# Top-two routed cross-attention followed by a gated FP4-weight MLP

A Trainium2 kernel in raw Bass, and a series of changes to it. Each change is traced through the code, then its result is given.

The kernel treats eight sequences in four chunks of two, and each chunk runs sixteen MLP steps over gate, up and down weights that were unpacked from 4-bit codes. While the MLP of one chunk runs, attention and the second normalisation of the next chunk's sequences are spread over the same steps, at places that `FIRST_STEPS` and `LATER_STEPS` name. TensorE makes the products and transposes, with `att_ps` shared by scores, probabilities, attention and the turned normalised rows; ScalarE and VectorE drain it, and Pool forms low parts, roots and, for every chunk but the last, the residual sum of the MLP. In those chunks the MLP result is turned in 32 by 32 blocks on VectorE, carried across partitions by transfers from the sync queue, added to `x_sb` and stored. All order between engines comes from counted semaphores written by hand.

## The inputs

The reference program's inputs, by name, type and shape:

~~~text
x: float32 [8, 256, 256]
ctx_2048: float32 [8, 64, 256]
itok_Sx4_0_63: int32 [256, 4]
g_xattn: float32 [1]
g_ffn: float32 [1]
L0_xattn_desc_router: float32 [64, 256]
L0_xattn_W_q: float32 [256, 256]
L0_xattn_b_q: float32 [256]
L0_ffn_gate_W_packed: int32 [2048, 128]
L0_ffn_gate_scales: float32 [2048, 8]
L0_ffn_up_W_packed: int32 [2048, 128]
L0_ffn_up_scales: float32 [2048, 8]
L0_ffn_down_W_packed: int32 [256, 1024]
L0_ffn_down_scales: float32 [256, 64]
~~~

## The kernel

This version passes the check below. Parts that the changes do not touch are left out, as marked.

~~~python
from contextlib import ExitStack
import concourse.bass as bass
from concourse import mybir
ALU = mybir.AluOpType
ACT = mybir.ActivationFunctionType
AXIS = mybir.AxisListType
F32 = mybir.dt.float32
F32R = mybir.dt.float32r
BF16 = mybir.dt.bfloat16
I32 = mybir.dt.int32
U32 = mybir.dt.uint32
U8 = mybir.dt.uint8
F8E5 = mybir.dt.float8e5
P = 128
LN_EPS = 1e-5
MASKED = -3.0e38
GELU_CUBIC = 0.044715
GELU_SCALE = 0.7978845608028654
MAGNITUDES = 0x0E0E0E0E
SIGNS = 0x80808080 - (1 << 32)
FP4_SHIFT = 16384.0
def build_program(
# ... lines 23 to 38 left out
):
    BATCH, SEQ, D = x.shape
    SETS = ctx_sets.shape[1]
    PICKS = token_sets.shape[1]
    MLP = gate_packed.shape[0]
    KT = D // P
    HALVES = SEQ // P
    CB = 2
    CHUNKS = BATCH // CB
    ST = SEQ
    TOK = CB * ST
    UNITS = MLP // P
    STEPS = CHUNKS * UNITS
    PAIRS = UNITS // 2
    SECTIONS = ((0, 1), (1, 2), (2, 4), (4, 6), (6, 8))
    BLK = 32
    SEGS = 6
    CODES = SEGS * P
    NB = 2 * P // BLK
    GU = 4 * P
    RING = 2
    BANKS = 4
    LAG = 2
    SCORE_SCALE = float(D) ** -0.5
    assert KT == 2 and HALVES == 2 and UNITS == 16 and P == HALVES * SETS and down_packed.shape[0] == D
    (TURN, STATS_1, SCORE, PICK, WEIGH, ATTEND, ADD, CENTER, SPLIT_HI, SPLIT_LO) = range(10)
    FIRST_STEPS = ((1, 1, 2, 3, 5, 6, 7, 9, 10, 10), (7, 8, 8, 9, 10, 11, 12, 14, 15, 15))
    LATER_STEPS = ((0, 0, 1, 2, 3, 4, 5, 7, 8, 8), (6, 6, 7, 8, 9, 10, 11, 13, 14, 14))
    OUT_TURN = (2, 3)
    OUT_ADD = (8, 10)
    BY_BLOCKS = CB
    SQ = 32
    GROUPS = P // SQ
    x_v = x.rearrange("b (p h) d -> p b (h d)", h=HALVES)
    out_v = out.rearrange("b (p h) d -> p b (h d)", h=HALVES)
    ctx_v = ctx_sets.rearrange("b n d -> n b d")
    packed_rows = [w.rearrange("(r p v) j -> p r (v j)", p=P, v=2) for w in (gate_packed, up_packed)]
    packed_down = down_packed.rearrange("(a h) (r j) -> h a r j", a=KT, j=P)
    scale_rows = [s.rearrange("(r p v) b -> p r (v b)", p=P, v=2) for s in (gate_scales, up_scales)]
    scale_down = down_scales.rearrange("(a h) b -> h a b", a=KT)
    with ExitStack() as stack:
        def sb(name, shape, dt=F32):
            return stack.enter_context(nc.sbuf_tensor(name, shape, dt))
        def psum(name, shape):
            return stack.enter_context(nc.psum_tensor(name, shape, F32))
        def sem(name):
            return stack.enter_context(nc.semaphore(name))
# ... lines 86 to 203 left out
        xt_hi_ready = sem("xt_hi_ready")
        xt_lo_ready = sem("xt_lo_ready")
        gate_done = sem("gate_done")
        up_done = sem("up_done")
        cubic_done = sem("cubic_done")
        tanh_done = sem("tanh_done")
        squared = sem("squared")
        gated = sem("gated")
        inter_done = sem("inter_done")
        inter_hi = sem("inter_hi")
        inter_lo = sem("inter_lo")
        down_done = sem("down_done")
        acc_copied = sem("acc_copied")
        out_turned = sem("out_turned")
        out_moved = [sem(f"out_moved{i}") for i in range(CB)]
        out_ready = sem("out_ready")
        last_down = sem("last_down")
        last_lo = sem("last_lo")
        def next_sequences(c, n, stage):
            steps = FIRST_STEPS if c == 0 else LATER_STEPS
            return [(c + 1) * CB + i for i in range(CB) if c + 1 < CHUNKS and n == steps[i][stage]]
        def tile_of(u):
            return 3 * (u // 2) + u % 2
        def down_tile_of(u):
            return 3 * (u // 2) + 2
        def tiles_after_gate(n):
            return [tile_of(n + 2)] if n > 1 and n + 2 < UNITS else []
        def tiles_after_up(n):
            return [down_tile_of(2)] if n == 2 else []
        def tiles_after_down(n):
            return [down_tile_of(n + 2)] if n % 2 == 1 and n > 1 and n + 2 < UNITS else []
        BANK, BEFORE, holder = {}, {}, {}
        def place(what, bank):
            BANK[what], BEFORE[what] = bank, holder.get(bank)
            holder[bank] = what
# ... lines 239 to 259 left out
        def bank_of(kind, i):
            if kind == "tile" and i in (3, 4):
                return acc_ps[:, i - 3, :]
            return ring_ps[:, BANK[kind, i], :]
        def normed_bank(b):
            return acc_ps[:, b, :] if b < CB else att_ps[:, b % CB, :]
        block = stack.enter_context(nc.Block())
        @block.sync
        def _(sp):
            def load_x(b0, b1, done):
                sp.dma_start(x_sb[:, b0:b1, :], x_v[:, b0:b1, :]).then_inc(done, 16)
            def load_rows(i, m, queue):
                r0, r1 = SECTIONS[i]
                queue.dma_start(packed[:, r0 // 2 % 2, r0 % 2:r0 % 2 + r1 - r0, m * 2 * P:(m + 1) * 2 * P],
                                packed_rows[m][:, r0:r1, :]).then_inc(packed_loaded[i], 16)
            def load_down(i):
                r0, r1 = SECTIONS[i]
                for a in range(KT):
                    at = (4 + a) * P
                    sp.dma_start(packed[:, r0 // 2 % 2, r0 % 2:r0 % 2 + r1 - r0, at:at + P],
                                 packed_down[:, a, r0:r1, :]).then_inc(packed_loaded[i], 16)
            def load_blocks(b):
                if b == BY_BLOCKS:
                    sp.wait_ge(scores_done, b - 1)
                else:
                    sp.wait_ge(x_t_copied, b)
                for k in range(KT):
                    for g in range(GROUPS):
                        at = k * P + g * SQ
                        sp.dma_start(x_t[g * SQ:(g + 1) * SQ, 0, k, :].rearrange("p (t c) -> p t c", c=SQ),
                                     x[b, :, at:at + SQ].rearrange("(t p) c -> p t c", p=SQ)).then_inc(blocks_loaded, 16)
            def load_ctx(b0, b1, done):
                for h in range(HALVES):
                    sp.dma_start(ctx_sb[h * SETS:(h + 1) * SETS, b0:b1, :], ctx_v[:, b0:b1, :]).then_inc(done, 16)
            load_x(0, 1, x_loaded[0])
            sp.dma_start(bq_sb[:, :], b_q.rearrange("(k p) -> p k", p=P),
# ... lines 296 to 302 left out
            for i in (1, 2):
                for m in range(2):
                    load_rows(i, m, sp)
                load_down(i)
            load_x(CB, 2 * CB, x_next_loaded)
            load_ctx(CB, BATCH, ctx_rest_loaded)
            load_blocks(BY_BLOCKS)
            for i in (3, 4):
                sp.wait_ge(compacted, 2 * (i - 2))
                for m in range(2):
                    load_rows(i, m, sp)
                load_down(i)
            load_x(2 * CB, BATCH, x_rest_loaded)
            def store(b):
                sp.wait_ge(out_ready, b + 1)
                sp.dma_start(out_v[:, b, :], x_sb[:, b, :]).then_inc(stored, 16)
            def move_out(b):
                sp.wait_ge(out_turned, b + 1)
                moved = out_tokens[b % CB].rearrange("p (ha g c) -> p ha g c", g=GROUPS, c=SQ)
                turned = out_blocks[b % CB].rearrange("p h a g c -> p (h a) g c")
                for g in range(GROUPS):
                    for t in range(GROUPS):
                        sp.dma_start(moved[t * SQ:(t + 1) * SQ, :, g, :],
                                     turned[g * SQ:(g + 1) * SQ, :, t, :]).then_inc(out_moved[b % CB], 16)
            for b in range(BY_BLOCKS + 1, 2 * CB + 1):
                load_blocks(b)
            for c in range(1, CHUNKS):
                if c + 1 < CHUNKS:
                    load_blocks((c + 1) * CB + 1)
                for i in range(CB):
                    move_out((c - 1) * CB + i)
                if c + 2 < CHUNKS:
                    load_blocks((c + 2) * CB)
                for i in range(CB):
                    store((c - 1) * CB + i)
            for b in range((CHUNKS - 1) * CB, BATCH):
                store(b)
            sp.wait_ge(stored, 16 * BATCH)
        @block.gpsimd
        def _(pool):
            pool.dma_start(tok_sb[:, :, :], token_sets.rearrange("(p h) k -> p h k", h=HALVES)).then_inc(tokens_loaded, 16)
            pool.memset(warm_src[:, :], 0.0).then_inc(warm_made, 1)
            pool.memset(ident[:, :], 0.0).then_inc(ident_made, 1)
            pool.iota(iota_i[:, :], [[1, SETS]], base=0, channel_multiplier=0).then_inc(iota_made, 1)
            pool.wait_ge(ident_made, 1)
            pool.affine_select(out=ident[:, :], in_=ident[:, :], compare_op=ALU.not_equal, fill=1.0, base=0,
                               pattern=[[-1, P]], channel_multiplier=1).then_inc(ident_made, 1)
            pool.memset(minus_half[:, :], -0.5).then_inc(minus_half_made, 1)
# ... lines 351 to 361 left out
            def root_2(b):
                pool.wait_ge(var_2_ready, b + 1)
                if b >= CB:
                    pool.wait_ge(normed_ready, HALVES * (b - CB + 1))
                pool.tensor_tensor(rstd_2[:, b % CB, :], var_2[:, b % CB, :], minus_half[:, :],
                                   ALU.pow).then_inc(rstd_2_ready, 1)
            def scale_rows_of(r, i):
                if r == 0 and i == 0:
                    pool.wait_ge(scales_loaded, 16 * 2)
                if i == 0:
                    pool.wait_ge(unpacked, r + 1)
                    if r >= 2:
                        pool.wait_ge(tile_turned, 3 * (r - 1))
                codes = code_bits[:, r % 2, :].bitcast(F8E5)[:, i * CODES:i * CODES + GU].rearrange(
                    "p (b k) -> p b k", k=BLK // 2)
# ... lines 377 to 380 left out
            def scale_down_of(r):
                if r == 0:
                    pool.wait_ge(down_scales_placed, 1)
                codes = code_bits[:, r % 2, :].bitcast(F8E5).rearrange("p (i w) -> p i w", i=2)[:, :, GU:CODES].rearrange(
                    "p i (b k) -> p i b k", k=BLK // 2)
                s = (scales_sb[:, r, 4:6, :].rearrange("p a b -> p (a b)").unsqueeze(1).unsqueeze(3)
                     .to_broadcast([P, 2, 2 * NB, BLK // 2]))
                pool.tensor_tensor(w_nat[:, r % 2, 2 * GU:3 * GU].rearrange("p (i b k) -> p i b k", i=2, k=BLK // 2),
                                   codes, s, ALU.mult).then_inc(scaled, 1)
            def low_part(s):
                pool.wait_ge(inter_hi, s + 1)
                if s >= RING:
                    pool.wait_ge(down_done, s - RING + 1)
                pool.tensor_tensor(act_lo[:, s % RING, :], act[:, s % RING, :],
                                   act_hi[:, s % RING, :].bitcast(F32), ALU.subtract).then_inc(inter_lo, 1)
            def add_output(b):
                pool.wait_ge(out_moved[b % CB], 16 * GROUPS * GROUPS * (b // CB + 1))
                pool.tensor_tensor(x_sb[:, b, :], out_tokens[b % CB], x_sb[:, b, :], ALU.add).then_inc(out_ready, 1)
            pool.wait_ge(small_loaded, 16)
            pool.tensor_copy(bq_wide[:, :, :], bq_sb[:, :].unsqueeze(2).to_broadcast([P, KT, P])).then_inc(bq_spread, 1)
            pool.wait_ge(mask_made, 1)
            pool.tensor_tensor(hits[:, 0:2], hits[:, 0:2], hits[:, 2:4], ALU.add).then_inc(mask_made, 1)
            pool.wait_ge(mask_made, 2)
            pool.tensor_tensor(allowed[:, :, :], hits[:, 0], hits[:, 1], ALU.add).then_inc(mask_made, 1)
            root_1(0)
            root_1(1)
            scale_rows_of(0, 0)
# ... lines 408 to 416 left out
            for c in range(CHUNKS):
                for n in range(UNITS):
                    s = c * UNITS + n
                    if c == 0 and n % 2 == 1 and n > 1 and (n + 3) // 2 < PAIRS:
                        for i in range(2):
                            scale_rows_of((n + 3) // 2, i)
                    if s >= 1:
                        low_part(s - 1)
                    for b in next_sequences(c, n, STATS_1):
                        root_1(b)
                    for b in next_sequences(c, n, ADD):
                        root_2(b)
                    if c == 0 and n % 2 == 0 and 2 <= n and n // 2 + 1 < PAIRS:
                        scale_down_of(n // 2 + 1)
                    if c > 0 and n in OUT_ADD:
                        add_output((c - 1) * CB + OUT_ADD.index(n))
        @block.scalar
        def _(sc):
            sc.dma_start(wq_sb[:, :, :], w_q.rearrange("(k p) d -> p k d", p=P)).then_inc(wq_loaded, 16)
            sc.dma_start(router_sb[:, :], router).then_inc(router_loaded, 16)
            sc.dma_start(packed[:, 0, 0:1, 2 * P:4 * P], packed_rows[1][:, 0:1, :]).then_inc(packed_loaded[0], 16)
            for m in range(2):
                sc.dma_start(scales_sb[:, :, 2 * m:2 * m + 2, :],
                             scale_rows[m].rearrange("p r (v b) -> p r v b", v=2)).then_inc(scales_loaded, 16)
            def compact(r):
                for i, (r0, _) in enumerate(SECTIONS):
                    if r == r0:
                        sc.wait_ge(packed_loaded[i], 16 * 4)
                if r >= 2:
                    sc.wait_ge(unpacked, r - 1)
                sc.activation(code_bytes[:, r % 2, 1, :].bitcast(U8),
                              packed[:, r // 2 % 2, r % 2, :].bitcast(U8).rearrange("p (j b) -> p j b", b=4)[:, :, 0],
                              ACT.Copy).then_inc(compacted, 1)
            def rows_high(u):
                sc.wait_ge(tile_turned, tile_of(u) + 1)
                sc.activation(w_hi[:, u, 0:GU], bank_of("tile", tile_of(u)), ACT.Copy,
                              scale=FP4_SHIFT).then_inc(rows_hi, 1)
            def down_tile_high(r):
                k = 3 * r + 2
                sc.wait_ge(tile_turned, k + 1)
                tile = bank_of("tile", k)
                sc.activation(w_hi[:, 2 * r:2 * r + 2, GU:CODES], tile.rearrange("p (v w) -> p v w", v=2),
                              ACT.Copy, scale=FP4_SHIFT).then_inc(down_hi, 1)
            def tile_high(k):
                r, t = divmod(k, 3)
                if t < 2:
                    rows_high(2 * r + t)
                else:
                    down_tile_high(r)
            def x_t_out(b):
                sc.wait_ge(x_turned, b + 1)
                sc.activation(x_t[:, b % CB, :, :], att_ps[:, b % CB, :].rearrange("p (k t) -> p k t", k=KT), ACT.Copy).then_inc(x_t_copied, 1)
            def lead_out(b):
                sc.wait_ge(lead_ready, b + 1)
                for k, factor in enumerate((-0.5, 0.5)):
                    i = sc.activation(lead_tanh[:, b % CB, :, k], lead[:, b % CB, :], ACT.Tanh, scale=factor)
                i.then_inc(lead_tanh_ready, 1)
            def probs_out(b):
                sc.wait_ge(probs_turned, b + 1)
                if b == 0:
                    sc.wait_ge(gates_ready, 2)
                if b < CB:
                    sc.activation(probs_t[0:SETS, b, :], acc_ps[0:SETS, b, ST:2 * ST], ACT.Copy,
                                  scale=half_gate[0:SETS, 0:1]).then_inc(probs_copied, 1)
                else:
                    sc.activation(probs_t[:, b % CB, 0:P], att_ps[:, b % CB, 0:P], ACT.Copy,
                                  scale=half_gate[:, 0:1]).then_inc(probs_copied, 1)
            def x_out(b):
                sc.wait_ge(normed_ready, HALVES * (b + 1))
                sc.activation(x_sb[:, b, :], att_ps[:, b % CB, :], ACT.Copy).then_inc(x_copied, 1)
            def normalise(b):
                q = b % CB
                sc.wait_ge(shift_2_ready, b - CB + 1)
                sc.wait_ge(ln2_turned, b - CB + 1)
                for h in range(HALVES):
                    sc.activation(normed[:, q, h, :].rearrange("p (i j) -> p i j", i=2),
                                  x_sb[:, b, h * D:(h + 1) * D].rearrange("p (j i) -> p i j", i=2), ACT.Identity,
                                  bias=shift_2[:, q, h:h + 1], scale=rstd_2[:, q, h:h + 1]).then_inc(normed_ready, 1)
            def ln2_high(b):
                sc.wait_ge(ln2_turned, b + 1)
                at = b % CB * ST
                sc.activation(xt_hi[:, b // CB % 2, :, at:at + ST], normed_bank(b).rearrange("p (k t) -> p k t", k=KT),
                              ACT.Copy).then_inc(xt_hi_ready, 1)
            def acc_out(c, slices):
                sc.wait_ge(down_done, UNITS * (c + 1))
                if c > 0:
                    sc.wait_ge(out_turned, CB * c)
                for a in slices:
                    sc.activation(out_t[:, a, :], acc_ps[:, a, :], ACT.Copy, scale=half_gate[:, 1:2]).then_inc(acc_copied, 1)
            def square(s):
                sc.wait_ge(gate_done, s + 1)
                if s >= RING:
                    sc.wait_ge(inter_lo, s - RING + 1)
                sc.activation(act[:, s % RING, :], bank_of("gate", s), ACT.Square).then_inc(squared, 1)
            def tanh(s):
                sc.wait_ge(cubic_done, s + 1)
                sc.activation(act[:, s % RING, :], act[:, s % RING, :], ACT.Tanh,
                              scale=GELU_SCALE * GELU_CUBIC).then_inc(tanh_done, 1)
            def high_part(s):
                sc.wait_ge(inter_done, s + 1)
                if s >= RING:
                    sc.wait_ge(down_done, s - RING + 1)
                sc.activation(act_hi[:, s % RING, :], act[:, s % RING, :], ACT.Copy).then_inc(inter_hi, 1)
# ... lines 520 to 553 left out
            tanh(1)
            for c in range(CHUNKS):
                for n in range(UNITS):
                    s = c * UNITS + n
                    if c == 0 and n > 0:
                        for k in tiles_after_down(n - 1):
                            tile_high(k)
                    for b in next_sequences(c, n, SPLIT_HI):
                        ln2_high(b)
                    for b in next_sequences(c, n, CENTER):
                        normalise(b)
                    if s >= 2:
                        square(s)
                    for b in next_sequences(c, n, ATTEND):
                        probs_out(b)
                    if c == 0:
                        for k in tiles_after_gate(n):
                            tile_high(k)
                    elif s >= 1:
                        high_part(s - 1)
                    if s >= 2:
                        tanh(s)
                    if c == 0 and s >= 1:
                        high_part(s - 1)
                    if c == 0:
                        for k in tiles_after_up(n):
                            tile_high(k)
                    for b in next_sequences(c, n, PICK):
                        lead_out(b)
                    if c == 0 and n % 2 == 1 and (n + 5) // 2 < PAIRS:
                        compact((n + 5) // 2)
                    if c > 0 and n == LAG - 1:
                        acc_out(c - 1, range(KT))
            s = STEPS - 1
            sc.wait_ge(down_done, s - RING + 1)
            for i in range(CB):
                sc.wait_ge(inter_done, s + 1 + i)
                half = slice(i * ST, (i + 1) * ST)
                sc.activation(act_hi[:, s % RING, half], act[:, s % RING, half], ACT.Copy).then_inc(inter_hi, 1)
        @block.vector
        def _(dve):
            reached = {}
            def mark(done, ins):
                assert done not in reached
                reached[done] = len(reached) + 1
                ins.then_inc(attn, 1)
            def after(done):
                dve.wait_ge(attn, reached[done])
            def half(b, h):
                return x_sb[:, b, h * D:(h + 1) * D]
            def turn_blocks(b):
                dve.wait_ge(blocks_loaded, 16 * KT * GROUPS * (b - BY_BLOCKS + 1))
                dve.wait_ge(scores_done, b)
                dve.transpose(x_t[:, 1, :, :].rearrange("p k t -> p (k t)"),
                              x_t[:, 0, :, :].rearrange("p k t -> p (k t)")).then_inc(x_t_copied, 1)
            def input_stats(b):
                if b < CB:
                    dve.wait_ge(x_loaded[b], 16)
                elif b == CB:
                    dve.wait_ge(x_next_loaded, 16)
                elif b == 2 * CB:
                    dve.wait_ge(x_rest_loaded, 16)
                for h in range(HALVES):
                    mark(("stats", b, h), dve.bn_stats(stats_1[:, b % CB, h, :], half(b, h)))
            def input_variance(b):
                for h in range(HALVES):
                    after(("stats", b, h))
                    mark(("moments", b, h), dve.bn_aggr(moments_1[:, b % CB, h, :], stats_1[:, b % CB, h, :]))
                after(("moments", b, HALVES - 1))
                dve.tensor_scalar(var_1[:, b % CB, :], moments_1[:, b % CB, :, 1], LN_EPS, None,
                                  ALU.add).then_inc(var_1_ready, 1)
            def read_scores(b):
                q = b % CB
# ... lines 627 to 638 left out
            def find_lead(b):
                q = b % CB
                after(("top8", b))
                dve.tensor_tensor(lead[:, q, :], top8[:, q, :, 1], top8[:, q, :, 0], ALU.subtract).then_inc(lead_ready, 1)
            def find_where(b):
                q = b % CB
                for h in range(HALVES):
                    i = dve.max_index(top8_at[:, q, h, :], top8[:, q, h, :], scores[:, q, h, :])
                mark(("top8_at", b), i)
                after(("top8_at", b))
                mark(("picked", b), dve.tensor_tensor(
                    picked[:, q], iota_i[:, :].unsqueeze(1).unsqueeze(1).to_broadcast([P, HALVES, 2, SETS]),
                    top8_at[:, q, :, 0:2].unsqueeze(3).to_broadcast([P, HALVES, 2, SETS]), ALU.is_equal))
            def weigh(b):
                q = b % CB
                dve.wait_ge(lead_tanh_ready, b + 1)
                after(("picked", b))
                mark(("weighed", b), dve.scalar_tensor_tensor(
                    picked[:, q], lead_tanh[:, q].unsqueeze(3).to_broadcast([P, HALVES, 2, SETS]), 1.0, picked[:, q],
                    ALU.add, ALU.mult))
                after(("weighed", b))
                dve.tensor_tensor(probs[:, q, :, :], picked[:, q, :, 0], picked[:, q, :, 1], ALU.add).then_inc(probs_ready, 1)
            def add_attention(b):
                dve.wait_ge(attended, b + 1)
                x_now = x_sb[:, b, :].rearrange("p (h d) -> p h d", h=HALVES)
                mark(("x_updated", b), dve.tensor_tensor(x_now, att_ps[:, :, 0:D], x_now, ALU.add))
# ... lines 665 to 673 left out
            def update_variance(b):
                q = b % CB
                for h in range(HALVES):
                    after(("stats_2", b, h))
                    mark(("moments_2", b, h), dve.bn_aggr(moments_2[:, q, h, :], stats_2[:, q, h, :]))
                after(("moments_2", b, HALVES - 1))
                dve.tensor_scalar(var_2[:, q, :], moments_2[:, q, :, 1], LN_EPS, None, ALU.add).then_inc(var_2_ready, 1)
            def normalise(b):
                q = b % CB
                dve.wait_ge(rstd_2_ready, b + 1)
                for h in range(HALVES):
                    dve.tensor_scalar(normed[:, q, h, :].rearrange("p (i j) -> p i j", i=2),
                                      att_ps[:, q, h * D:(h + 1) * D].rearrange("p (j i) -> p i j", i=2),
                                      moments_2[:, q, h, 0:1], rstd_2[:, q, h:h + 1],
                                      ALU.subtract, ALU.mult).then_inc(normed_ready, 1)
            def find_shift(b):
                q = b % CB
                dve.wait_ge(rstd_2_ready, b + 1)
                dve.scalar_tensor_tensor(shift_2[:, q, :], moments_2[:, q, :, 0], -1.0, rstd_2[:, q, :],
                                         ALU.mult, ALU.mult).then_inc(shift_2_ready, 1)
            def ln2_low(b):
                dve.wait_ge(xt_hi_ready, b + 1)
                at = b % CB * ST
                dve.tensor_tensor(xt_lo[:, b // CB % 2, :, at:at + ST],
                                  normed_bank(b).rearrange("p (k t) -> p k t", k=KT),
                                  xt_hi[:, b // CB % 2, :, at:at + ST].bitcast(F32), ALU.subtract).then_inc(xt_lo_ready, 1)
            def turn_output(b):
                dve.wait_ge(acc_copied, KT * (b // CB + 1))
                if b < CB:
                    dve.wait_ge(tile_turned, 3 * PAIRS)
                else:
                    dve.wait_ge(out_moved[b % CB], 16 * GROUPS * GROUPS * (b // CB))
                at = b % CB * ST
                dve.transpose(out_blocks[b % CB].rearrange("p h a g c -> p a h g c"),
                              out_t[:, :, at:at + ST].rearrange("p a (h g c) -> p a h g c", h=HALVES, c=SQ)
                              ).then_inc(out_turned, 1)
            def unpack(r, stage):
                both = code_bytes[:, r % 2, :, :].rearrange("p i w -> p (i w)")
                if stage == 0:
                    dve.wait_ge(compacted, r + 1)
                    dve.tensor_scalar(code_bytes[:, r % 2, 0, :], code_bytes[:, r % 2, 1, :], 4, None,
                                      ALU.logical_shift_left).then_inc(lined_up, 1)
                elif stage == 1:
                    dve.wait_ge(lined_up, 2 * r + 1)
                    if r > 0:
                        dve.wait_ge(unpacked, r)
                    dve.tensor_scalar(magnitudes[:, :], both, 3, MAGNITUDES, ALU.logical_shift_right,
                                      ALU.bitwise_and).then_inc(lined_up, 1)
                else:
                    dve.wait_ge(lined_up, 2 * r + 2)
                    if r >= 2:
                        dve.wait_ge(scaled, 3 * (r - 1))
                    dve.scalar_tensor_tensor(code_bits[:, r % 2, :], both, SIGNS, magnitudes[:, :], ALU.bitwise_and,
                                             ALU.bitwise_or).then_inc(unpacked, 1)
            def rows_low(u):
                dve.wait_ge(rows_hi, u + 1)
                dve.scalar_tensor_tensor(w_lo[:, u, 0:GU], bank_of("tile", tile_of(u)), FP4_SHIFT,
                                         w_hi[:, u, 0:GU].bitcast(F32), ALU.mult, ALU.subtract).then_inc(rows_lo, 1)
# ... lines 732 to 749 left out
            def gated_of(s):
                dve.wait_ge(tanh_done, s + 1)
                a = act[:, s % RING, :]
                dve.scalar_tensor_tensor(a, a, 1.0, bank_of("gate", s), ALU.add, ALU.mult).then_inc(gated, 1)
            def inter_of(s):
                dve.wait_ge(up_done, s + 1)
# ... lines 756 to 763 left out
            for e in range(KT):
                dve.tensor_scalar(wq_sb[:, e, :], wq_sb[:, e, :], wq_mean_neg[:, e:e + 1], None,
                                  ALU.add).then_inc(wq_centered, 1)
            dve.wait_ge(iota_made, 1)
            dve.wait_ge(tokens_loaded, 16)
# ... lines 769 to 821 left out
            for c in range(CHUNKS):
                for n in range(UNITS):
                    s = c * UNITS + n
                    if c == 0 and n > 0:
                        tiles_low(tiles_after_down(n - 1))
                    if s >= 2:
                        cubic(s)
                    if c == 0:
                        tiles_low(tiles_after_gate(n))
                    for b in next_sequences(c, n, PICK):
                        read_scores(b)
                        find_top(b)
                        find_lead(b)
                    for b in next_sequences(c, n, WEIGH):
                        find_where(b)
                    for b in next_sequences(c, n, SPLIT_LO):
                        ln2_low(b)
                    if s >= 2:
                        gated_of(s)
                    if 2 <= s < STEPS - 1:
                        inter_of(s)
                    if c == 0:
                        tiles_low(tiles_after_up(n))
                    for b in next_sequences(c, n, ADD):
                        add_attention(b)
                        update_stats(b)
                        update_variance(b)
                    for b in next_sequences(c, n, WEIGH):
                        weigh(b)
                    for b in next_sequences(c, n + 1, CENTER):
                        find_shift(b)
                    if c == 0 and n % 2 == 0 and n > 0 and n // 2 + 2 < PAIRS:
                        for stage in range(3):
                            unpack(n // 2 + 2, stage)
                    for b in next_sequences(c, n, TURN):
                        turn_blocks(b)
                    for b in next_sequences(c, n, STATS_1):
                        input_stats(b)
                        input_variance(b)
                    if c > 0 and n in OUT_TURN:
                        turn_output((c - 1) * CB + OUT_TURN.index(n))
            s = STEPS - 1
            dve.wait_ge(up_done, s + 1)
            dve.wait_ge(gated, s + 1)
            for i in range(CB):
                half = slice(i * ST, (i + 1) * ST)
                dve.tensor_tensor(act[:, s % RING, half], act[:, s % RING, half], bank_of("up", s)[:, half],
                                  ALU.mult).then_inc(inter_done, 1)
            dve.wait_ge(down_done, s - RING + 1)
            for i in range(CB):
                half = slice(i * ST, (i + 1) * ST)
                dve.wait_ge(inter_hi, s + 1 + i)
                dve.tensor_tensor(act_lo[:, s % RING, half], act[:, s % RING, half],
                                  act_hi[:, s % RING, half].bitcast(F32), ALU.subtract).then_inc(last_lo, 1)
            for i in range(CB):
                b = (CHUNKS - 1) * CB + i
                dve.wait_ge(last_down, i + 1)
                dve.scalar_tensor_tensor(x_sb[:, b, :], acc_ps[:, i, :], half_gate[:, 1:2], x_sb[:, b, :],
                                         ALU.mult, ALU.add).then_inc(out_ready, 1)
        @block.tensor
        def _(pe):
            def warm(times):
                for _ in range(times):
                    pe.matmul(ring_ps[:, 0, 0:2 * P], warm_src[:, 0:P], warm_src[:, :], start=True, stop=True)
# ... lines 886 to 901 left out
                for e in range(KT):
                    i = pe.matmul(acc_ps[:, 0, KT * SETS:(KT + 1) * SETS], bq_wide[:, e, :], router_t[:, e, :],
                                  start=(e == 0), stop=(e == KT - 1))
                i.then_inc(bias_done, 1)
            def attention_bank(b):
                pe.wait_ge(xt_lo_ready, b - CB + 1)
                pe.wait_ge(var_2_ready, b)
                if b < 2 * CB:
                    pe.wait_ge(x_copied, b - CB + 1)
            def turn_x(b):
                if b == 0:
                    pe.wait_ge(ident_made, 2)
                pe.wait_ge(x_loaded[b], 16)
                for h in range(HALVES):
                    for k in range(KT):
                        at = k * ST + h * P
                        i = pe.transpose(att_ps[:, b % CB, at:at + P],
                                         x_sb[:, b, h * D + k * P:h * D + (k + 1) * P], ident[:, :])
                i.then_inc(x_turned, 1)
            def score(b):
# ... lines 922 to 932 left out
            def add_x(b):
                pe.wait_ge(scores_read, b + 1)
                pe.matmul(att_ps[:, b % CB, :], ident[:, :], x_sb[:, b, :], start=True, stop=False)
# ... lines 936 to 946 left out
            def attend_first(b):
# ... lines 948 to 950 left out
                for h in range(HALVES):
                    i = pe.matmul(att_ps[:, b, h * D:(h + 1) * D], probs_t[0:SETS, b, h * P:(h + 1) * P],
                                  ctx_sb[0:SETS, b, :], start=False, stop=(h == HALVES - 1))
                i.then_inc(attended, 1)
            def attend(b):
                pe.wait_ge(probs_copied, b + 1)
                if b == CB:
                    pe.wait_ge(ctx_rest_loaded, 16 * HALVES)
                    pe.wait_ge(x_copied, CB)
                pe.wait_ge(xt_lo_ready, b)
                for h in range(HALVES):
                    sets = slice(h * SETS, (h + 1) * SETS)
                    i = pe.matmul(att_ps[:, h, 0:D], probs_t[sets, b % CB, 0:P], ctx_sb[sets, b, :], start=True, stop=True)
                i.then_inc(attended, 1)
            def turn_normed(b):
                for h in range(HALVES):
                    pe.wait_ge(normed_ready, HALVES * b + h + 1)
                    for k in range(KT):
                        at = k * ST + h * P
                        i = pe.transpose(normed_bank(b)[:, at:at + P], normed[:, b % CB, h, k * P:(k + 1) * P], ident[:, :])
                i.then_inc(ln2_turned, 1)
            def bank_free(kind, i):
# ... lines 973 to 984 left out
            def turn_tile(k):
                r, t = divmod(k, 3)
                pe.wait_ge(scaled, 3 * r + (2 if t < 2 else 3))
                bank_free("tile", k)
                for o in range(4):
                    if t < 2:
                        m, i2 = divmod(o, 2)
                        at = i2 * GU + (2 * m + t) * P
                    else:
                        at = 2 * GU + o * P
                    i = pe.transpose(bank_of("tile", k)[:, o * P:(o + 1) * P], w_nat[:, r % 2, at:at + P], ident[:, :])
                i.then_inc(tile_turned, 1)
            def project(c, n, m, into, tok=slice(0, TOK)):
                first, last = True, (KT - 1, 2)
# ... lines 999 to 1004 left out
            def gate(s):
# ... lines 1006 to 1008 left out
                elif n == 0:
                    pe.wait_ge(xt_lo_ready, CB * (c + 1))
                bank_free("gate", s)
                project(c, n, 0, bank_of("gate", s)).then_inc(gate_done, 1)
            def up(s):
                c, n = divmod(s, UNITS)
                bank_free("up", s)
                project(c, n, 1, bank_of("up", s)).then_inc(up_done, 1)
            def down(s):
# ... lines 1018 to 1023 left out
                if n == 0 and c > 0:
                    pe.wait_ge(acc_copied, KT * c)
                for part in range(3):
                    if part == 2:
# ... lines 1028 to 1034 left out
            def down_turned(s, seqs, parts):
                n = s % UNITS
                for part in parts:
                    for i in seqs:
                        for h in range(HALVES):
                            t = (i * HALVES + h) * P
                            lhs = act_lo if part == 2 else act_hi
                            wt = w_lo if part == 1 else w_hi
                            ins = pe.matmul(acc_ps[:, i, h * D:(h + 1) * D], lhs[:, s % RING, t:t + P], wt[:, n, GU:CODES],
                                            start=(n == 0 and part == 0 and h == 0),
                                            stop=(n == UNITS - 1 and part == 2 and h == HALVES - 1))
                return ins
            def down_last_chunk(s):
                pe.wait_ge(inter_hi, s + 1)
                if s % UNITS == 0:
                    pe.wait_ge(acc_copied, KT * (CHUNKS - 1))
                down_turned(s, range(CB), (0, 1))
                pe.wait_ge(inter_lo, s + 1)
                down_turned(s, range(CB), (2,)).then_inc(down_done, 1)
            def down_last_step():
                s = STEPS - 1
                for i in range(CB):
                    pe.wait_ge(inter_hi, s + 1 + i)
                    down_turned(s, (i,), (0, 1))
                    pe.wait_ge(last_lo, i + 1)
                    down_turned(s, (i,), (2,)).then_inc(last_down, 1)
            pe.wait_ge(warm_made, 1)
            warm(14)
            turn_x(0)
            turn_router()
            fold_router()
            fold_bias()
            score(0)
            turn_x(1)
            add_x(0)
            score(1)
# ... lines 1071 to 1080 left out
            first_half, second_half = slice(0, ST), slice(ST, TOK)
            pe.wait_ge(xt_lo_ready, 1)
            for kind, u in (("gate", 0), ("up", 0), ("gate", 1)):
                if kind == "gate":
# ... lines 1085 to 1088 left out
            turn_tile(3)
            pe.wait_ge(xt_lo_ready, 2)
            for kind, u, done in (("gate", 0, gate_done), ("up", 0, up_done), ("gate", 1, gate_done)):
                project(0, u, 0 if kind == "gate" else 1, bank_of(kind, u), second_half).then_inc(done, 1)
            turn_tile(4)
            up(1)
            for c in range(CHUNKS):
                for n in range(UNITS):
# ... lines 1097 to 1106 left out
                    if c == 0 and n >= 2:
                        for k in tiles_after_up(n):
                            turn_tile(k)
                    if LAG <= s < (CHUNKS - 1) * UNITS + LAG:
                        down(s - LAG)
                    elif s >= LAG:
                        down_last_chunk(s - LAG)
                    for b in next_sequences(c, n, SCORE):
                        score(b)
                    for b in next_sequences(c, n, ATTEND):
                        attend(b)
                    for b in next_sequences(c, n, CENTER):
                        turn_normed(b)
                    if c == 0:
                        for k in tiles_after_down(n):
                            turn_tile(k)
            for s in range(STEPS - LAG, STEPS - 1):
                down_last_chunk(s)
            down_last_step()
_INS = ["x", "ctx_2048", "itok_Sx4_0_63", "g_xattn", "g_ffn", "L0_xattn_desc_router", "L0_xattn_W_q", "L0_xattn_b_q",
        "L0_ffn_gate_W_packed", "L0_ffn_gate_scales", "L0_ffn_up_W_packed", "L0_ffn_up_scales",
        "L0_ffn_down_W_packed", "L0_ffn_down_scales"]
_OUTS = [((8, 256, 256), "float32")]
def kernel(**inputs):
    import numpy as _np
    import concourse.bacc as _bacc
# ... lines 1133 to 1136 left out
    for name in _INS:
        a = _np.ascontiguousarray(inputs[name])
        arrays[f"in_{name}_dram"] = a
        args.append(nc.dram_tensor(f"in_{name}_dram", a.shape, _mybir.dt.from_np(a.dtype), kind="ExternalInput").ap())
    for i, (shape, dtype) in enumerate(_OUTS):
        dt = _mybir.dt.from_np(_np.dtype(dtype))
        args.append(nc.dram_tensor(f"out_{i}_dram", shape, dt, kind="ExternalOutput").ap())
# ... lines 1144 to 1148 left out
~~~

## The check

Each version is built for the chip and then run in the instruction-level simulator with its race detector on. The run must end, and the outputs must be finite and agree with the reference within bounds. A version can fail by a data race (a PSUM bank conflict among them), a semaphore race, a deadlock, NaN or inf, wrong values, a read of memory that it has not written, or a refusal by the build. The simulator fills memory that was never written with NaN and refuses most reads of bytes that still belong to an earlier tile.

## Change 1, to the kernel above

~~~diff
--- before.py
+++ after.py
@@ -62,7 +62,7 @@
     SCORE_SCALE = float(D) ** -0.5
     assert KT == 2 and HALVES == 2 and UNITS == 16 and P == HALVES * SETS and down_packed.shape[0] == D
     (TURN, STATS_1, SCORE, PICK, WEIGH, ATTEND, ADD, CENTER, SPLIT_HI, SPLIT_LO) = range(10)
-    FIRST_STEPS = ((1, 1, 2, 3, 5, 6, 7, 9, 10, 10), (7, 8, 8, 9, 10, 11, 12, 14, 15, 15))
+    FIRST_STEPS = ((1, 1, 2, 3, 5, 6, 7, 8, 9, 10), (8, 9, 9, 10, 11, 12, 13, 14, 15, 15))
     LATER_STEPS = ((0, 0, 1, 2, 3, 4, 5, 7, 8, 8), (6, 6, 7, 8, 9, 10, 11, 13, 14, 14))
     OUT_TURN = (2, 3)
     OUT_ADD = (8, 10)
@@ -560,12 +560,8 @@
                             tile_high(k)
                     for b in next_sequences(c, n, SPLIT_HI):
                         ln2_high(b)
-                    for b in next_sequences(c, n, CENTER):
-                        normalise(b)
                     if s >= 2:
                         square(s)
-                    for b in next_sequences(c, n, ATTEND):
-                        probs_out(b)
                     if c == 0:
                         for k in tiles_after_gate(n):
                             tile_high(k)
@@ -580,6 +576,10 @@
                             tile_high(k)
                     for b in next_sequences(c, n, PICK):
                         lead_out(b)
+                    for b in next_sequences(c, n, ATTEND):
+                        probs_out(b)
+                    for b in next_sequences(c, n, CENTER):
+                        normalise(b)
                     if c == 0 and n % 2 == 1 and (n + 5) // 2 < PAIRS:
                         compact((n + 5) // 2)
                     if c > 0 and n == LAG - 1:
@@ -834,6 +834,8 @@
                         find_lead(b)
                     for b in next_sequences(c, n, WEIGH):
                         find_where(b)
+                    for b in next_sequences(c, n, CENTER):
+                        find_shift(b)
                     for b in next_sequences(c, n, SPLIT_LO):
                         ln2_low(b)
                     if s >= 2:
@@ -848,8 +850,6 @@
                         update_variance(b)
                     for b in next_sequences(c, n, WEIGH):
                         weigh(b)
-                    for b in next_sequences(c, n + 1, CENTER):
-                        find_shift(b)
                     if c == 0 and n % 2 == 0 and n > 0 and n // 2 + 2 < PAIRS:
                         for stage in range(3):
                             unpack(n // 2 + 2, stage)
~~~

The change moves `probs_out` and `normalise` behind `tanh` and `lead_out` in the ScalarE step, moves `find_shift` into the CENTER step itself, and shifts several `FIRST_STEPS` entries. Two things are to be checked: whether the waits linking `find_shift`, `normalise`, `turn_normed` and `ln2_high` form no cycle across the engines' orders, and whether `attend` and `attention_bank` still find `att_ps` drained under the new steps.

VectorE issues `find_shift(b)` behind `cubic(s)` and ahead of `gated_of(s)`. It waits for `rstd_2_ready`, raised by Pool's `root_2(b)` in the ADD step: 7 and 13 against CENTER 8 and 14 in `FIRST_STEPS`, 5 and 11 against 7 and 13 in `LATER_STEPS`. On ScalarE `normalise(b)` follows `tanh(s)`, whose `cubic_done` count comes from `cubic(s)`, ahead of `find_shift`. `turn_normed(b)` stands behind `down(s - LAG)` in TensorE's CENTER step, and `ln2_high(b)` comes one ScalarE step later. Every wait points to an earlier step or an earlier place in the same step, so no circle closes.

`attention_bank(3)` needs `var_2_ready` at 3, from `update_variance(2)` in step 7, and `xt_lo_ready` at 2, which TensorE already awaits ahead of the loop. SCORE is step 9, and `turn_normed(2)` touches only bank 0. `attend(3)` in step 12 waits for `xt_lo_ready` at 3, from `ln2_low(2)` in step 10, itself behind `xt_hi_ready`, and for `probs_copied` at 4. Both banks of `att_ps` are therefore drained before it writes them.

Verdict: it passes the check.

Result: the version passed the check.

## Change 2, on top of change 1

~~~diff
--- before.py
+++ after.py
@@ -215,7 +215,7 @@
         down_done = sem("down_done")
         acc_copied = sem("acc_copied")
         out_turned = sem("out_turned")
-        out_moved = [sem(f"out_moved{i}") for i in range(CB)]
+        out_moved = sem("out_moved")
         out_ready = sem("out_ready")
         last_down = sem("last_down")
         last_lo = sem("last_lo")
@@ -323,7 +323,7 @@
                 for g in range(GROUPS):
                     for t in range(GROUPS):
                         sp.dma_start(moved[t * SQ:(t + 1) * SQ, :, g, :],
-                                     turned[g * SQ:(g + 1) * SQ, :, t, :]).then_inc(out_moved[b % CB], 16)
+                                     turned[g * SQ:(g + 1) * SQ, :, t, :]).then_inc(out_moved, 16)
             for b in range(BY_BLOCKS + 1, 2 * CB + 1):
                 load_blocks(b)
             for c in range(1, CHUNKS):
@@ -394,7 +394,7 @@
                 pool.tensor_tensor(act_lo[:, s % RING, :], act[:, s % RING, :],
                                    act_hi[:, s % RING, :].bitcast(F32), ALU.subtract).then_inc(inter_lo, 1)
             def add_output(b):
-                pool.wait_ge(out_moved[b % CB], 16 * GROUPS * GROUPS * (b // CB + 1))
+                pool.wait_ge(out_moved, 16 * GROUPS * GROUPS * (b + 1))
                 pool.tensor_tensor(x_sb[:, b, :], out_tokens[b % CB], x_sb[:, b, :], ALU.add).then_inc(out_ready, 1)
             pool.wait_ge(small_loaded, 16)
             pool.tensor_copy(bq_wide[:, :, :], bq_sb[:, :].unsqueeze(2).to_broadcast([P, KT, P])).then_inc(bq_spread, 1)
@@ -702,7 +702,7 @@
                 if b < CB:
                     dve.wait_ge(tile_turned, 3 * PAIRS)
                 else:
-                    dve.wait_ge(out_moved[b % CB], 16 * GROUPS * GROUPS * (b // CB))
+                    dve.wait_ge(out_moved, 16 * GROUPS * GROUPS * (b - CB + 1))
                 at = b % CB * ST
                 dve.transpose(out_blocks[b % CB].rearrange("p h a g c -> p a h g c"),
                               out_t[:, :, at:at + ST].rearrange("p a (h g c) -> p a h g c", h=HALVES, c=SQ)
~~~

The change replaces the two `out_moved` semaphores with one that both output slots share, and recomputes the counts awaited in `add_output` and `turn_output`. Two things are to be checked: whether `out_moved` at `16 * GROUPS * GROUPS * (b + 1)` proves that every transfer of `move_out(b)` has landed while `move_out(b + 1)` may be in flight, and whether `turn_output`'s count proves its `out_blocks` slot fully read.

With `GROUPS` at 4, each `move_out` issues sixteen transfers of +16, so sequences 0 and 1 together add 512 to the one `out_moved`. `move_out(1)` waits only for `out_turned` at 2, raised by VectorE's `turn_output(1)` in step 3 of chunk 1. Pool reaches `add_output(0)` in step 8 and awaits 256. No line holds back `move_out(1)` until `move_out(0)` has landed. The Trainium skill's page "DMA: Bandwidth & Descriptors" states that completion is not FIFO per issuing engine, and that two DMAs in flight on one semaphore can fill each other's count. Fifteen transfers of sequence 0 give 240 and one of sequence 1 gives 16. The wait can then pass while a block of `out_tokens[0]` is still missing, and the sum into `x_sb` would use stale data, on a chip too.

`turn_output(2)` awaits `16 * GROUPS * GROUPS * (2 - CB + 1)`, again 256 out of a possible 512, so that count alone does not name the transfers that read `out_blocks[0]`. It runs only in chunk 2, step 2, so the semaphore race is met first at `add_output(0)`.

Verdict: it fails with a semaphore race.

Result: the version failed with a semaphore race.

~~~text
SemaphoreRace: Pool (I-416) waits for semaphore $176 out_moved >= 256, which can be met by SP (I-120) (incremented it to 16), SP (I-121) (incremented it to 32), SP (I-122) (incremented it to 48), SP (I-123) (incremented it to 64), SP (I-124) (incremented it to 80), SP (I-125) (incremented it to 96), SP (I-126) (incremented it to 112), SP (I-127) (incremented it to 128), SP (I-128) (incremented it to 144), SP (I-129) (incremented it to 160), SP (I-130) (incremented it to 176), SP (I-131) (incremented it to 192), SP (I-132) (incremented it to 208), SP (I-133) (incremented it to 224), SP (I-134) (incremented it to 240), SP (I-135) (incremented it to 256) and also by SP (I-137) (incremented it to 272), SP (I-138) (incremented it to 288), SP (I-139) (incremented it to 304), SP (I-140) (incremented it to 320), SP (I-141) (incremented it to 336), SP (I-142) (incremented it to 352), SP (I-143) (incremented it to 368), SP (I-144) (incremented it to 384), SP (I-145) (incremented it to 400), SP (I-146) (incremented it to 416), SP (I-147) (incremented it to 432), SP (I-148) (incremented it to 448), SP (I-149) (incremented it to 464), SP (I-150) (incremented it to 480), SP (I-151) (incremented it to 496), SP (I-152) (incremented it to 512): on hardware the wait may pass after either.
~~~

## Change 3, on top of change 1

This one passes the check and is taken as given; later changes start from it.

~~~diff
--- before.py
+++ after.py
@@ -958,6 +958,8 @@
                     pe.wait_ge(ctx_rest_loaded, 16 * HALVES)
                     pe.wait_ge(x_copied, CB)
                 pe.wait_ge(xt_lo_ready, b)
+                if b >= 3 * CB:
+                    pe.wait_ge(out_ready, (b // CB - 2) * CB)
                 for h in range(HALVES):
                     sets = slice(h * SETS, (h + 1) * SETS)
                     i = pe.matmul(att_ps[:, h, 0:D], probs_t[sets, b % CB, 0:P], ctx_sb[sets, b, :], start=True, stop=True)
~~~

## Change 4, on top of change 3

~~~diff
--- before.py
+++ after.py
@@ -908,6 +908,8 @@
                 pe.wait_ge(var_2_ready, b)
                 if b < 2 * CB:
                     pe.wait_ge(x_copied, b - CB + 1)
+                if b >= 3 * CB:
+                    pe.wait_ge(out_ready, b - 3 * CB + 1)
             def turn_x(b):
                 if b == 0:
                     pe.wait_ge(ident_made, 2)
@@ -958,8 +960,6 @@
                     pe.wait_ge(ctx_rest_loaded, 16 * HALVES)
                     pe.wait_ge(x_copied, CB)
                 pe.wait_ge(xt_lo_ready, b)
-                if b >= 3 * CB:
-                    pe.wait_ge(out_ready, (b // CB - 2) * CB)
                 for h in range(HALVES):
                     sets = slice(h * SETS, (h + 1) * SETS)
                     i = pe.matmul(att_ps[:, h, 0:D], probs_t[sets, b % CB, 0:P], ctx_sb[sets, b, :], start=True, stop=True)
~~~

The change moves the TensorE wait on `out_ready` from `attend` to `attention_bank`, with a count for each sequence instead of each chunk. Two things are to be checked: whether `out_ready` can reach `b - 3 * CB + 1` without work that TensorE issues after `attention_bank(b)`, and whether the remaining waits in `attend` order its writes to both `att_ps` banks after every earlier reader.

`attention_bank` now awaits `out_ready` at 1 for sequence 6 and at 2 for sequence 7, both treated in chunk 2 at TensorE steps of 32 or more. Pool raises those counts with `add_output(0)` at step 24 and `add_output(1)` at step 26. The latest `down` they need is `down(23)` at TensorE step 25, through the `down_done` count of 24 in `low_part(25)`; the `high_part(25)` that it awaits follows `square(26)`, whose `gate(26)` is also work of chunk 1. `move_out(0)` and `move_out(1)` precede `load_blocks(6)` on the sync queue. Nothing issued after the wait is needed to satisfy it.

`attend(b)` writes columns `0:D` of both banks and keeps two waits that matter. `probs_copied` at `b + 1` shows that `probs_out(b)` has read bank `b % CB`, and those probabilities come from `weigh(b)`, behind `read_scores(b)` in VectorE's queue. `xt_lo_ready` at `b` shows that `ln2_low(b - 1)` has read the other bank; it waited for `xt_hi_ready` at `b`, so `ln2_high(b - 1)` is finished too, and `add_attention(b - 1)` precedes it on VectorE. `add_output` reads `out_tokens` and `x_sb`, never `att_ps`, so removing its count there uncovers no reader.

Verdict: it passes the check.

Result: the version passed the check.
